# A change to a kernel

A Trainium2 kernel in Tile for eight cores. Each change is traced through the code before it is run; then its result is given, and at the end why.

## The inputs

From the reference program:

~~~python
kernel_name = 'mk_adj_ffn_d1_adj_r2_994187'
~~~

The reference program's inputs, by name, type and shape, before any split over the cores:

~~~text
x: bfloat16 [8192, 128]
adj: bfloat16 [8192, 8192]
L0_gnn_W: bfloat16 [128, 128]
L0_ffn_ln1_w: bfloat16 [128]
L0_ffn_ln2_w: bfloat16 [128]
L0_ffn_wq: bfloat16 [128, 128]
L0_ffn_wk: bfloat16 [64, 128]
L0_ffn_wv: bfloat16 [64, 128]
L0_ffn_wo: bfloat16 [128, 128]
L0_ffn_router_w: bfloat16 [8, 128]
L0_ffn_w1: bfloat16 [8, 341, 128]
L0_ffn_w2: bfloat16 [8, 128, 341]
L0_ffn_w3: bfloat16 [8, 341, 128]
~~~

## The kernel

This version passes the check below.

~~~python
from contextlib import ExitStack
import ml_dtypes
import numpy as np
import concourse.bass as bass
from concourse import mybir
F32 = mybir.dt.float32
F16 = mybir.dt.float16
BF16 = mybir.dt.bfloat16
F8 = mybir.dt.float8e4
ACTF = mybir.ActivationFunctionType
ALU = mybir.AluOpType
AXX = mybir.AxisListType.X
NT, NC, NB = 8192, 8, 8
HID, NE = 341, 8
HF = HID * NE
NK = 22
PAIRS = [(t, e) for e in range(NE) for t in range(NK) if max(128 * t, HID * e) < min(128 * t + 128, HID * e + HID)]
NP = len(PAIRS)
N_AT = 16
def input_shard_spec():
    return {}
def _tables():
    inv = 1.0 / 10000.0 ** (np.arange(0, 32, 2, dtype=np.float32) / 32)
    fr = np.outer(np.arange(NT, dtype=np.float32), inv)
    emb = np.concatenate([fr, fr], axis=-1).astype(np.float32)
    rope = np.zeros((NC, 128, NB, 2, 128), np.float32)
    for c in range(NC):
        for j, f in enumerate((np.cos, np.sin)):
            rope[c, :, :, j] = np.tile(f(emb[c::8]).T, (4, 1)).reshape(128, NB, 128)
    mask = np.zeros((NC, 128, 2, 2, 2, 32), np.float32)
    k = np.arange(128)
    key = 8 * (k % 16) + k // 16
    for c in range(NC):
        m = (key[:, None] <= 8 * np.arange(16)[None] + c).astype(np.float32)
        mask[c, :, :, 0, :, :16] = m[:, None, None]
        mask[c, :, :, 0, :, 16:] = 1.0
        mask[c, :, :, 1, :, 16:] = m[:, None, None]
    cst = np.zeros((128, NP + 2), np.float32)
    for n, (t, e) in enumerate(PAIRS):
        h = 128 * t + np.arange(128)
        cst[:, n] = 0.5 * ((h >= HID * e) & (h < HID * e + HID))
    dup = (np.arange(128) // 32) % 2
    cst[:, NP] = dup
    cst[:, NP + 1] = 1.0 - 2.0 * dup
    return rope.reshape(NC, 128, NB * 256), mask.reshape(NC, 128, 256).astype(ml_dtypes.bfloat16), cst
def _gnn_order():
    t_in = [4.3 + 1.59 * (n + 1) for n in range(4 * NB)]
    s_ok = [1e9] * NB
    free, slot, ready, left = list(range(N_AT)), {}, {}, {}
    todo = [(i, b) for i in range(NB) for b in range(NB)]
    order, t, n = [], 4.3, 0
    while n < 4 * NB or todo:
        if n < 4 * NB and t_in[n] <= t and free:
            i, q = divmod(n, 4)
            slot[i, q] = free.pop(0)
            t += 1.1
            ready[i, q] = t + 1.4
            left[i, q] = 2
            if q == 3:
                s_ok[i] = t + (7.0 if i < NB - 1 else 4.0)
            order.append(("T", i, q))
            n += 1
            continue
        for i, b in todo:
            if ready.get((i, b // 2), 1e9) <= t and s_ok[b] <= t:
                todo.remove((i, b))
                t += 0.55
                order.append(("P", i, b))
                left[i, b // 2] -= 1
                if not left[i, b // 2]:
                    free.append(slot[i, b // 2])
                break
        else:
            t += 0.05
    return order, slot
def kernel(tc, ins, outs):
    nc = tc.nc
    out = outs[0]
    rope_np, mask_np, cst_np = _tables()
    rope_d = nc.inline_tensor(rope_np, name="rope_tab")
    mask_d = nc.inline_tensor(mask_np, name="mask_tab")
    cst_d = nc.inline_tensor(cst_np, name="cst_tab")
    id_d = nc.inline_tensor(np.eye(128, dtype=np.float32), name="eye_tab")
    pid = nc.sync.partition_id()
    x_src = ins["x"][:, :].rearrange("(a p c) d -> c p a d", c=NC, p=128)[bass.ds(pid, 1)].rearrange("o p a d -> (o p) a d")
    a_src = ins["adj"][:, :].rearrange("(a p c) j -> c a p j", c=NC, p=128)[bass.ds(pid, 1)]
    rope_src = rope_d[:, :, :][bass.ds(pid, 1)].rearrange("o p (a f) -> (o p) a f", a=NB)
    out_v = out[:, :].rearrange("(a p c) d -> a p c d", p=128, c=NC)
    es = ExitStack()
    with es:
        sb = es.enter_context(tc.sbuf_pool(name="sb", bufs=1))
        wk = es.enter_context(tc.sbuf_pool(name="wk", bufs=2))
        ps = es.enter_context(tc.psum_pool(name="ps", bufs=1))
        def ps_s(shape, dt=F32, name="s"):
            return ps.tile(shape, dt, name=name, tag="s", bufs=2)
        def ps_m(shape, dt=F32, name="m"):
            return ps.tile(shape, dt, name=name, tag="m", bufs=1)
        x_bf = sb.tile([128, NB, 128], BF16, name="x_bf")
        nc.sync.dma_start(out=x_bf[:], in_=x_src)
        idf = sb.tile([128, 128], F32, name="idf")
        nc.scalar.dma_start(out=idf[:], in_=id_d[:, :])
        wg_n = sb.tile([128, 128], BF16, name="wg_n")
        nc.scalar.dma_start(out=wg_n[:], in_=ins["L0_gnn_W"][:, :])
        cst = sb.tile([128, NP + 2], F32, name="cst")
        nc.scalar.dma_start(out=cst[:], in_=cst_d[:, :])
        wq_n = sb.tile([128, 128], BF16, name="wq_n")
        nc.scalar.dma_start(out=wq_n[:], in_=ins["L0_ffn_wq"][:, :])
        wkv_n = sb.tile([128, 128], BF16, name="wkv_n")
        nc.scalar.dma_start(out=wkv_n[0:64, :], in_=ins["L0_ffn_wk"][:, :])
        nc.scalar.dma_start(out=wkv_n[64:128, :], in_=ins["L0_ffn_wv"][:, :])
        wo_n = sb.tile([128, 128], BF16, name="wo_n")
        nc.scalar.dma_start(out=wo_n[:], in_=ins["L0_ffn_wo"][:, :])
        rw_n = sb.tile([8, 128], BF16, name="rw_n")
        nc.scalar.dma_start(out=rw_n[:], in_=ins["L0_ffn_router_w"][:, :])
        ln_n = sb.tile([128, 2], BF16, name="ln_n")
        nc.scalar.dma_start(out=ln_n[:, 0:1], in_=ins["L0_ffn_ln1_w"].rearrange("(c o) -> c o", o=1))
        nc.scalar.dma_start(out=ln_n[:, 1:2], in_=ins["L0_ffn_ln2_w"].rearrange("(c o) -> c o", o=1))
        mask = sb.tile([128, 8, 32], BF16, name="mask")
        idb = sb.tile([128, 128], BF16, name="idb")
        nc.vector.tensor_copy(idb[:], idf[:])
        idh = sb.tile([128, 128], F16, name="idh")
        nc.vector.tensor_copy(idh[:], idf[:])
        mhalf = sb.tile([128, 8], F32, name="mhalf")
        nc.gpsimd.memset(mhalf[:], -0.5)
        def powm(o, i, n):
            nc.gpsimd.tensor_tensor(o, i, mhalf[:, :n], ALU.pow)
        S_all = [sb.tile([128, NC, 128], F16, name=f"S{a}") for a in range(NB)]
        S_own = [sb.tile([128, 128], F16, name=f"So{a}") for a in range(NB)]
        KV = [sb.tile([128, NC, 192], F16, name=f"KV{a}") for a in range(NB)]
        KV_own = [sb.tile([128, 192], F16, name=f"KVo{a}") for a in range(NB)]
        Kp = [sb.tile([128, 8, 128], F16, name=f"Kp{a}") for a in range(NB)]
        QT = sb.tile([128, NB, 2, 128], F16, name="QT")
        V = [sb.tile([128, 8, 2, 33], F16, name=f"V{a}") for a in range(NB)]
        for a in range(NB):
            nc.gpsimd.memset(V[a][:, :, :, 32:33], 1.0)
        dinv = sb.tile([128, NB], F32, name="dinv")
        x1 = [sb.tile([128, 128], F32, name=f"x1_{a}") for a in range(NB)]
        mvx = sb.tile([128, NB, 2], F32, name="mvx")
        rrx = sb.tile([128, NB, 2], F32, name="rrx")
        R_all = [t[:].bitcast(BF16) for t in S_all]
        lsave = sb.tile([128, NB, 4], F32, name="lsave")
        diagP = []
        for t in range(4):
            P = sb.tile([128, 2, 2, 2, 128], BF16, name=f"dP{t}")
            if t:
                nc.gpsimd.memset(P[:].rearrange("p g s h q -> p (g s h) q")[:, :, 0 : 32 * t], 0.0)
            diagP.append(P)
        shared = [t[:] for t in S_all + KV]
        cc = es.enter_context(tc.collective(replica_groups=[list(range(NC))], shared_outs=shared, sems=3 * NB))
        def allgather(dst, src, slot):
            inc = cc.remote_dma_broadcast_einops(dst, src, remote_sem=cc.sems[slot], repeat="R p f -> S p R f")
            cc.wait_inc(cc.sems[slot], inc, acquire=[dst])
        acc = [ps.tile([128, 4, 128], F32, name=f"acc{i}", tag=f"acc{i}", bufs=1) for i in range(2)]
        acc_started = [False, False]
        def acc_mm(i, lhsT, rhs):
            t = acc[i % 2]
            nc.tensor.matmul(t[:, i // 2, :], lhsT, rhs, start=not acc_started[i % 2], stop=True, skip_group_check=True)
            acc_started[i % 2] = True
        gnn = ExitStack()
        atp = gnn.enter_context(tc.sbuf_pool(name="atp", bufs=1))
        anp = gnn.enter_context(tc.sbuf_pool(name="anp", bufs=4))
        AT_slots = [atp.tile([128, 2, NC, 128], BF16, name=f"at{i}") for i in range(N_AT)]
        s32 = atp.tile([128, NB, 128], F32, name="s32")
        order, slot = _gnn_order()
        WgT = sb.tile([128, 128], BF16, name="WgT")
        pw = ps_m([128, 128], BF16)
        nc.tensor.transpose(pw[:], wg_n[:], idb[:])
        nc.vector.tensor_copy(WgT[:], pw[:])
        mv0 = sb.tile([128, NB, 2], F32, name="mv0")
        for a in range(NB):
            st = wk.tile([128, 6], F32, name="st")
            nc.vector.bn_stats(st[:], x_bf[:, a, :])
            nc.vector.bn_aggr(mv0[:, a, :], st[:])
        ve0 = sb.tile([128, NB], F32, name="ve0")
        nc.vector.tensor_scalar(ve0[:], mv0[:, :, 1], 1e-5, None, ALU.add)
        r0 = sb.tile([128, NB], F32, name="r0")
        powm(r0[:], ve0[:], NB)
        def support(a):
            ln = wk.tile([128, 128], F16, name="ln")
            nc.vector.tensor_scalar(ln[:], x_bf[:, a, :], mv0[:, a, 0:1], r0[:, a : a + 1], ALU.subtract, ALU.mult)
            pt = ps_m([128, 128], F16)
            nc.tensor.transpose(pt[:], ln[:], idh[:])
            lnT = wk.tile([128, 128], F16, name="lnT")
            nc.vector.tensor_copy(lnT[:], pt[:])
            pp = ps_m([128, 128])
            nc.tensor.matmul(pp[:], lnT[:], WgT[:], start=True, stop=True)
            nc.vector.tensor_copy(s32[:, a, :], pp[:])
        rs = {}
        def transposes(a, q):
            if q == 0:
                rs[a] = wk.tile([128, 4], F32, name="rs")
            An = anp.tile([128, 2048], BF16, name="An")
            nc.sync.dma_start(out=An[:], in_=a_src[:, a].rearrange("o p j -> (o p) j")[:, q * 2048 : q * 2048 + 2048])
            if q < 3:
                junk = wk.tile([128, 2048], BF16, name="junk", bufs=1)
                nc.scalar.activation(junk[:], An[:], ACTF.Copy, accum_out=rs[a][:, q : q + 1])
            else:
                junk = wk.tile([128, 1024], BF16, name="junk8", bufs=1)
                nc.vector.scalar_tensor_tensor(junk[:], An[:, 0:1024], 1.0, An[:, 1024:2048], ALU.mult, ALU.add, accum_out=rs[a][:, q : q + 1])
            pt = ps_s([128, 2, NC, 128], BF16)
            Av = An[:].rearrange("p (b l c) -> p b c l", b=2, c=NC)
            for b2 in range(2):
                for c in range(NC):
                    nc.tensor.transpose(pt[:, b2, c, :], Av[:, b2, c, :], idb[:])
            at = AT_slots[slot[a, q]]
            nc.vector.tensor_copy(at[:].rearrange("p b c i -> p (b c i)"), pt[:].rearrange("p b c i -> p (b c i)"))
            if q == 3:
                r3 = wk.tile([128, 1], F32, name="r3")
                nc.vector.tensor_reduce(r3[:], rs[a][:], AXX, ALU.add)
                deg = wk.tile([128, 1], F32, name="deg")
                nc.vector.tensor_scalar(deg[:], r3[:], 1.0, None, ALU.add)
                powm(dinv[:, a : a + 1], deg[:], 1)
                nc.vector.tensor_scalar(S_own[a][:], s32[:, a, :], dinv[:, a : a + 1], None, ALU.mult)
                allgather(S_all[a][:], S_own[a][:], a)
                acc_mm(a, idh[:], S_own[a][:])
        def product(i, b):
            at = AT_slots[slot[i, b // 2]]
            for c in range(NC):
                acc_mm(i, at[:, b % 2, c, :], S_all[b][:, c, :])
        lnw = sb.tile([128, 2], F32, name="lnw")
        Wn = sb.tile([128, 3, 128], BF16, name="Wn")
        Wr = sb.tile([128, 3, 128], BF16, name="Wr")
        WvT = sb.tile([128, 64], BF16, name="WvT")
        WoT = sb.tile([128, 128], BF16, name="WoT")
        RwT = sb.tile([128, 8], F32, name="RwT")
        def att_weights():
            nc.sync.dma_start(out=mask[:], in_=mask_d[:, :, :][bass.ds(pid, 1)].rearrange("o p l -> (o p) l"))
            nc.vector.tensor_copy(lnw[:], ln_n[:])
            def rot_weights(m, src):
                for u in range(2):
                    wn = Wn[:, m, :].rearrange("c (g u f d) -> c g u f d", g=2, u=2, f=2)[:, :, u]
                    wr = Wr[:, m, :].rearrange("c (g u f d) -> c g u f d", g=2, u=2, f=2)[:, :, u]
                    nc.vector.tensor_copy(wn, src)
                    nc.vector.tensor_scalar(wr[:, :, 0, :], src[:, :, 1, :], -1.0, None, ALU.mult)
                    nc.vector.tensor_copy(wr[:, :, 1, :], src[:, :, 0, :])
            pt = ps_m([128, 128], BF16)
            nc.tensor.transpose(pt[:], wq_n[:], idb[:])
            qv = pt[:].rearrange("c (g h f d) -> c h g f d", g=2, h=2, f=2)
            for h2 in range(2):
                rot_weights(h2, qv[:, h2])
            pt = ps_m([128, 128], BF16)
            nc.tensor.transpose(pt[:], wkv_n[:], idb[:])
            rot_weights(2, pt[:, 0:64].rearrange("c (g f d) -> c g f d", g=2, f=2))
            nc.vector.tensor_copy(WvT[:], pt[:, 64:128])
            pt = ps_m([128, 128], BF16)
            nc.tensor.transpose(pt[:], wo_n[:], idb[:])
            nc.vector.tensor_copy(WoT[:], pt[:])
            pt = ps_m([128, 8], BF16)
            nc.tensor.transpose(pt[:], rw_n[:], idb[0:8, 0:8])
            nc.vector.tensor_copy(RwT[:], pt[:])
        def tail(a):
            rp = wk.tile([128, 2, 128], F32, name="rp", bufs=3)
            nc.sync.dma_start(out=rp[:].rearrange("p t l -> p (t l)"), in_=rope_src[:, a])
            t1 = wk.tile([128, 128], F32, name="t1")
            nc.vector.tensor_scalar(t1[:], acc[a % 2][:, a // 2, :], dinv[:, a : a + 1], 0.0, ALU.mult, ALU.max)
            nc.vector.tensor_tensor(x1[a][:], t1[:], x_bf[:, a, :], ALU.add)
            st = wk.tile([128, 6], F32, name="st")
            nc.vector.bn_stats(st[:], x1[a][:])
            nc.vector.bn_aggr(mvx[:, a, :], st[:])
            v2 = wk.tile([128, 2], F32, name="v2")
            nc.vector.tensor_scalar(v2[:, 0:1], mvx[:, a, 1:2], 1.0 + 1e-6, 1e-11, ALU.mult, ALU.add)
            nc.vector.tensor_scalar(v2[:, 1:2], mvx[:, a, 1:2], 1e-5, None, ALU.add)
            powm(rrx[:, a, :], v2[:], 2)
            hn = wk.tile([128, 128], F32, name="hn")
            nc.vector.tensor_scalar(hn[:], x1[a][:], mvx[:, a, 0:1], rrx[:, a, 0:1], ALU.subtract, ALU.mult)
            yield
            pt = ps_m([128, 128])
            nc.tensor.transpose(pt[:], hn[:], idf[:])
            hT = wk.tile([128, 2, 128], BF16, name="hT")
            nc.vector.tensor_scalar(hT[:, 0, :], pt[:], lnw[:, 0:1], None, ALU.mult)
            nc.vector.scalar_tensor_tensor(hT[:, 1, :], pt[:], lnw[:, 0:1], hT[:, 0, :], ALU.mult, ALU.subtract)
            yield
            pn = ps_m([128, 3, 128])
            for m in range(3):
                for u in range(2):
                    nc.tensor.matmul(pn[:, m, :], Wn[:, m, :], hT[:, u, :], start=(u == 0), stop=(u == 1))
            ta = wk.tile([128, 3, 128], F32, name="ta")
            nc.vector.tensor_tensor(ta[:], pn[:], rp[:, 0:1, :].to_broadcast([128, 3, 128]), ALU.mult)
            yield
            pr = ps_m([128, 512])
            prv = pr[:, 0:384].rearrange("p (m l) -> p m l", m=3)
            for m in range(3):
                for u in range(2):
                    nc.tensor.matmul(prv[:, m, :], Wr[:, m, :], hT[:, u, :], start=(u == 0), stop=(u == 1))
            for hf in range(2):
                for u in range(2):
                    nc.tensor.matmul(pr[64 * hf : 64 * hf + 64, 384:448], WvT[:], hT[:, u, 64 * hf : 64 * hf + 64], start=(u == 0), stop=(u == 1))
            tb = wk.tile([128, 3, 128], F32, name="tb")
            nc.vector.tensor_tensor(tb[:], prv, rp[:, 1:2, :].to_broadcast([128, 3, 128]), ALU.mult)
            nc.vector.tensor_copy(KV_own[a][:, 128:192], pr[:, 384:448])
            ks = wk.tile([128, 128], F32, name="ks")
            nc.vector.tensor_tensor(ks[:], ta[:, 2, :], tb[:, 2, :], ALU.add)
            k16 = wk.tile([128, 128], F16, name="k16")
            nc.vector.tensor_scalar(k16[:], ks[:], cst[:, NP + 1 : NP + 2], None, ALU.mult)
            nc.vector.scalar_tensor_tensor(KV_own[a][:, 0:128], ks[:], cst[:, NP : NP + 1], k16[:], ALU.mult, ALU.add)
            allgather(KV[a][:], KV_own[a][:], NB + a)
            nc.vector.tensor_tensor(QT[:, a], ta[:, 0:2, :], tb[:, 0:2, :], ALU.add)
            yield
            yield
            yield
            nc.vector.tensor_copy(Kp[a][:].rearrange("p s (c r) -> p s c r", c=NC), KV[a][:, :, 0:128].rearrange("p c (s r) -> p s c r", r=16))
            vt = wk.tile([128, 4, 128], F16, name="vt")
            nc.vector.tensor_copy(vt[:].rearrange("p s (c r) -> p s c r", c=NC), KV[a][:, :, 128:192].rearrange("p c (s r) -> p s c r", r=16))
            yield
            pv = ps_m([128, 4, 128], F16)
            for t in range(4):
                nc.tensor.transpose(pv[:, t, :], vt[:, t, :], idh[:])
            for h in range(2):
                nc.vector.tensor_copy(V[a][:, 4 * h : 4 * h + 4, :, 0:32], pv[:, :, 64 * h : 64 * h + 64].rearrange("p t (g d) -> p t g d", g=2))
            yield
        late = {}
        def moe_weights():
            moe = es.enter_context(tc.sbuf_pool(name="moe", bufs=1, reuse_waits="tile"))
            mwk = es.enter_context(tc.sbuf_pool(name="mwk", bufs=2, reuse_waits="tile"))
            late["mwk"] = mwk
            late["W1T"] = W1T = moe.tile([128, NK, 128], BF16, name="W1T")
            late["W3T"] = W3T = moe.tile([128, NK, 128], BF16, name="W3T")
            late["W2T"] = W2T = moe.tile([128, NP, 128], BF16, name="W2T")
            late["R_own"] = [moe.tile([128, 128], BF16, name=f"Ro{a}") for a in range(NB)]
            wn = []
            for n in ("L0_ffn_w1", "L0_ffn_w3"):
                w = mwk.tile([128, NK, 128], BF16, name="wn", bufs=2)
                nc.gpsimd.memset(w[32:64, NK - 1, :], 0.0)
                nc.gpsimd.memset(w[64:128, NK - 1, :], 0.0)
                src = ins[n][:, :, :].rearrange("e h c -> (e h) c")
                nc.sync.dma_start(out=w[:, 0 : NK - 1, :], in_=src[0 : 128 * (NK - 1)].rearrange("(t p) c -> p t c", p=128))
                nc.sync.dma_start(out=w[0 : HF - 128 * (NK - 1), NK - 1, :], in_=src[128 * (NK - 1) :])
                wn.append(w)
            w2n = mwk.tile([128, NK * 128], BF16, name="w2n", bufs=1)
            nc.gpsimd.memset(w2n[:, HF:], 0.0)
            nc.sync.dma_start(out=w2n[:, 0:HF].rearrange("c (e h) -> c e h", e=NE), in_=ins["L0_ffn_w2"][:, :, :].rearrange("e c h -> c e h"))
            yield
            yield
            for w, WT in zip(wn, (W1T, W3T)):
                for t0 in range(0, NK, 4):
                    n = min(4, NK - t0)
                    pt = ps_m([128, 4, 128], BF16)
                    for t in range(n):
                        nc.tensor.transpose(pt[:, t, :], w[:, t0 + t, :], idb[:])
                    nc.vector.tensor_copy(WT[:, t0 : t0 + n, :], pt[:, 0:n, :])
                    yield
            for p0 in range(0, NP, 4):
                n = min(4, NP - p0)
                pt = ps_m([128, 4, 128], BF16)
                for j in range(n):
                    t = PAIRS[p0 + j][0]
                    nc.tensor.transpose(pt[:, j, :], w2n[:, 128 * t : 128 * t + 128], idb[:])
                for j in range(n):
                    nc.vector.tensor_scalar(W2T[:, p0 + j, :], pt[:, j, :], cst[:, p0 + j : p0 + j + 1], None, ALU.mult)
                yield
        fronts = {}
        def front(a):
            mwk, yb = late["mwk"], ybs[a]
            pt = ps_m([128, 128], F16)
            nc.tensor.transpose(pt[:], yb[:].rearrange("p h d -> p (h d)"), idh[:])
            yT = mwk.tile([128, 128], F16, name="yT")
            nc.vector.tensor_copy(yT[:], pt[:])
            yr = mwk.tile([128, 128], F32, name="yr")
            nc.vector.tensor_scalar(yr[:], x1[a][:], mvx[:, a, 0:1], rrx[:, a, 1:2], ALU.subtract, ALU.mult)
            yield
            po = ps_m([128, 128])
            nc.tensor.matmul(po[:], yT[:], WoT[:], start=True, stop=True)
            xa = mwk.tile([128, 128], F32, name="xa")
            nc.vector.tensor_tensor(xa[:], po[:], yr[:], ALU.add)
            sq = mwk.tile([128, 128], F32, name="sq")
            ss = mwk.tile([128, 1], F32, name="ss")
            nc.vector.scalar_tensor_tensor(sq[:], xa[:], 1.0, xa[:], ALU.mult, ALU.mult, accum_out=ss[:])
            ms = mwk.tile([128, 1], F32, name="ms")
            nc.vector.tensor_scalar(ms[:], ss[:], 1.0 / 128, 1e-6, ALU.mult, ALU.add)
            rf = mwk.tile([128, 1], F32, name="rf")
            powm(rf[:], ms[:], 1)
            base = mwk.tile([128, 128], F32, name="base")
            nc.gpsimd.tensor_tensor(base[:], xa[:], x1[a][:], ALU.add)
            fl = mwk.tile([128, 128], F32, name="fl")
            nc.vector.tensor_scalar(fl[:], xa[:], rf[:], None, ALU.mult)
            yield
            pf = ps_m([128, 128])
            nc.tensor.transpose(pf[:], fl[:], idf[:])
            fTb = mwk.tile([128, 128], F16, name="fTb")
            nc.vector.tensor_scalar(fTb[:], pf[:], lnw[:, 1:2], None, ALU.mult)
            fT = mwk.tile([128, 128], F32, name="fT")
            nc.vector.tensor_scalar(fT[:], pf[:], lnw[:, 1:2], None, ALU.mult)
            yield
            pr = ps_m([128, 8])
            nc.tensor.matmul(pr[:], fT[:], RwT[:], start=True, stop=True)
            lg = mwk.tile([128, 8], F32, name="lg")
            nc.vector.tensor_copy(lg[:], pr[:])
            m8 = mwk.tile([128, 8], F32, name="m8")
            nc.vector.max(m8[:], lg[:])
            nm = mwk.tile([128, 1], F32, name="nm")
            nc.vector.tensor_scalar(nm[:], m8[:, 0:1], -1.0, None, ALU.mult)
            yield
            ex = mwk.tile([128, 8], F32, name="ex")
            Z = mwk.tile([128, 1], F32, name="Z")
            nc.scalar.activation(ex[:], lg[:], ACTF.Exp, bias=nm[:], accum_out=Z[:])
            em = mwk.tile([128, 8], F32, name="em")
            s2_ = mwk.tile([128, 1], F32, name="s2_")
            nc.vector.scalar_tensor_tensor(em[:], lg[:], m8[:, 1:2], ex[:], ALU.is_ge, ALU.mult, accum_out=s2_[:])
            den = mwk.tile([128, 1], F32, name="den")
            nc.vector.scalar_tensor_tensor(den[:], Z[:], 1e-9, s2_[:], ALU.mult, ALU.add)
            rd = mwk.tile([128, 1], F32, name="rd")
            nc.vector.reciprocal(rd[:], den[:])
            gt = mwk.tile([128, 8], F32, name="gt")
            nc.vector.tensor_scalar(gt[:], em[:], rd[:], None, ALU.mult)
            fronts[a] = fTb, gt, base
            yield
        def experts(a):
            mwk, W1T, W3T, W2T, R_own = (late[n] for n in ("mwk", "W1T", "W3T", "W2T", "R_own"))
            fTb, gt, base = fronts[a]
            hh = [mwk.tile([128, 2, 128], BF16, name="hh", bufs=NK) for _ in range(NK // 2)]
            def act_part(n, h):
                th = mwk.tile([128, 2, 128], F32, name="th")
                nc.scalar.activation(th[:], h[:, 0:2], ACTF.Tanh, scale=0.5)
                qq = mwk.tile([128, 2, 128], F32, name="qq")
                nc.vector.scalar_tensor_tensor(qq[:], th[:], 1.0, h[:, 0:2], ALU.add, ALU.mult)
                nc.vector.tensor_tensor(hh[n][:], qq[:], h[:, 2:4], ALU.mult)
            pend = None
            for n in range(NK // 2):
                h = ps.tile([128, 4, 128], F32, name="h13", tag=f"acc{n % 2}", bufs=1)
                for j in range(2):
                    nc.tensor.matmul(h[:, j, :], W1T[:, 2 * n + j, :], fTb[:], start=True, stop=True)
                for j in range(2):
                    nc.tensor.matmul(h[:, 2 + j, :], W3T[:, 2 * n + j, :], fTb[:], start=True, stop=True)
                if pend:
                    act_part(*pend)
                pend = (n, h)
                yield
            act_part(*pend)
            yield
            prev = base
            for half in range(2):
                pm = ps_m([128, 4, 128])
                for e4 in range(4):
                    mine = [k for k in range(NP) if PAIRS[k][1] == 4 * half + e4]
                    for k in mine:
                        t = PAIRS[k][0]
                        nc.tensor.matmul(pm[:, e4, :], hh[t // 2][:, t % 2, :], W2T[:, k, :], start=(k == mine[0]), stop=(k == mine[-1]))
                for e4 in range(4):
                    e = half * 4 + e4
                    nxt = R_own[a] if e == NE - 1 else mwk.tile([128, 128], F32, name="mo")
                    nc.vector.scalar_tensor_tensor(nxt[:], pm[:, e4, :], gt[:, e : e + 1], prev[:], ALU.mult, ALU.add)
                    prev = nxt
                yield
            allgather(R_all[a], R_own[a][:], 2 * NB + a)
            nc.sync.dma_start(out=out_v[a], in_=R_all[a])
        SC = float(32.0**-0.5)
        def scores(a, s0):
            diag = s0 >= 8 * a
            q0 = 16 * (s0 - 8 * a) if diag else 0
            sc = ps_s([128, 2, 2, 2, 128])
            for s2 in range(2):
                s = s0 + s2
                for g in range(2):
                    gs = slice(64 * g, 64 * g + 64)
                    nc.tensor.matmul(sc[:, g, s2, :, q0:], Kp[s // 8][gs, s % 8, :], QT[gs, a, :, q0:], start=True, stop=True)
            P = diagP[q0 // 32] if diag else wk.tile([128, 2, 2, 2, 128], BF16, name="P", bufs=3)
            Pf = P[:].rearrange("p g s h q -> p (g s h) q")
            nc.scalar.activation(Pf[:, :, q0:], sc[:].rearrange("p g s h q -> p (g s h) q")[:, :, q0:], ACTF.Exp, scale=SC)
            if diag:
                nc.vector.tensor_tensor(Pf[:, :, q0 : q0 + 32], Pf[:, :, q0 : q0 + 32], mask[:], ALU.mult)
            return P
        ybs = {}
        cur = {}
        def values(a, s0, P):
            if s0 == 0:
                cur["O"] = ps.tile([128, 4, 33], F32, name="O", tag="o", bufs=1)
            O = cur["O"]
            for s2 in range(2):
                s = s0 + s2
                for g in range(2):
                    for h2 in range(2):
                        nc.tensor.matmul(
                            O[:, 2 * g + h2, :], P[:, g, s2, h2, :], V[s // 8][:, s % 8, g, :],
                            start=(s == 0 and g == 0 and h2 == 0), stop=True, skip_group_check=True,
                        )
            if s0 == 8 * a + 6:
                nc.vector.tensor_copy(lsave[:, a, :], O[:, :, 32])
                rl = wk.tile([128, 4], F32, name="rl")
                nc.vector.reciprocal(rl[:], lsave[:, a, :])
                yb = wk.tile([128, 4, 32], F16, name="yb", bufs=NB)
                nc.vector.tensor_tensor(yb[:], O[:, :, 0:32], rl[:].rearrange("p (h o) -> p h o", o=1).to_broadcast([128, 4, 32]), ALU.mult)
                ybs[a] = yb
        pos = 0
        emitted_tails = set()
        gens = []
        left = {i: NB for i in range(NB)}
        def gnn_step():
            nonlocal pos
            k, i, j = order[pos]
            if k == "T":
                transposes(i, j)
            else:
                product(i, j)
                left[i] -= 1
                if not left[i]:
                    gens.append(("tail", i, tail(i)))
            if pos in (3, 7, 11, 15, 19, 23, 27):
                support(1 + pos // 4)
            if pos == 30:
                att_weights()
            pos += 1
        def advance(kind):
            done = False
            for item in [it for it in gens if it[0] == kind]:
                done = True
                try:
                    next(item[2])
                except StopIteration:
                    gens.remove(item)
                    if kind == "tail":
                        emitted_tails.add(item[1])
                    else:
                        ended.add((kind, item[1]))
            return done
        ended = set()
        started = set()
        def start(kind, i, make):
            if (kind, i) not in started:
                started.add((kind, i))
                gens.append((kind, i, make()))
        def backlog():
            if pos < len(order):
                gnn_step()
            advance("tail")
        def post_step():
            if len(emitted_tails) < NB:
                return
            if ("w", 0) not in started:
                gnn.close()
                start("w", 0, moe_weights)
            advance("w")
            if ("w", 0) not in ended:
                return
            for a in range(NB):
                if a in ybs and (a == 0 or ("front", a - 1) in ended) and (a < 2 or ("experts", a - 2) in ended):
                    start("front", a, lambda: front(a))
                if ("front", a) in ended and (a == 0 or ("experts", a - 1) in ended):
                    start("experts", a, lambda: experts(a))
            advance("front")
            advance("experts")
        support(0)
        while 0 not in emitted_tails:
            backlog()
        quanta = [(a, s0) for a in range(NB) for s0 in range(0, 8 * a + 8, 2)]
        pend = []
        for a, s0 in quanta:
            while a not in emitted_tails:
                backlog()
            P = scores(a, s0)
            if len(pend) == 2:
                values(*pend.pop(0))
            pend.append((a, s0, P))
            for _ in range(2):
                backlog()
                post_step()
        for p in pend:
            values(*p)
        while ("experts", NB - 1) not in ended:
            post_step()
~~~

## The check

Each version is built for the chip and then run in the instruction-level simulator with its race detector on. The run must end, and the outputs must be finite and agree with the reference within bounds. A version can fail by a data race, a semaphore race, a deadlock, NaN or inf, wrong values, a read of memory that it has not written, or a refusal by the build. The simulator fills memory that was never written with NaN and refuses most reads of bytes that still belong to an earlier tile. Tile gives a tile its slot at its first write; tiles of one tag take their slots in the order in which the code first writes them, while other ready work may be reordered; a deadlock over slots is found when the kernel is built.

## Change 1, to the kernel above

~~~diff
--- before.py
+++ after.py
@@ -178,10 +178,12 @@
         def support(a):
             ln = wk.tile([128, 128], F16, name="ln")
             nc.vector.tensor_scalar(ln[:], x_bf[:, a, :], mv0[:, a, 0:1], r0[:, a : a + 1], ALU.subtract, ALU.mult)
+            yield "m"
             pt = ps_m([128, 128], F16)
             nc.tensor.transpose(pt[:], ln[:], idh[:])
             lnT = wk.tile([128, 128], F16, name="lnT")
             nc.vector.tensor_copy(lnT[:], pt[:])
+            yield "m"
             pp = ps_m([128, 128])
             nc.tensor.matmul(pp[:], lnT[:], WgT[:], start=True, stop=True)
             nc.vector.tensor_copy(s32[:, a, :], pp[:])
@@ -204,16 +206,18 @@
                     nc.tensor.transpose(pt[:, b2, c, :], Av[:, b2, c, :], idb[:])
             at = AT_slots[slot[a, q]]
             nc.vector.tensor_copy(at[:].rearrange("p b c i -> p (b c i)"), pt[:].rearrange("p b c i -> p (b c i)"))
-            if q == 3:
-                r3 = wk.tile([128, 1], F32, name="r3")
-                nc.vector.tensor_reduce(r3[:], rs[a][:], AXX, ALU.add)
-                deg = wk.tile([128, 1], F32, name="deg")
-                nc.vector.tensor_scalar(deg[:], r3[:], 1.0, None, ALU.add)
-                powm(dinv[:, a : a + 1], deg[:], 1)
-                nc.vector.tensor_scalar(S_own[a][:], s32[:, a, :], dinv[:, a : a + 1], None, ALU.mult)
-                allgather(S_all[a][:], S_own[a][:], a)
-                acc_mm(a, idh[:], S_own[a][:])
+        def degrees(a):
+            r3 = wk.tile([128, 1], F32, name="r3")
+            nc.vector.tensor_reduce(r3[:], rs[a][:], AXX, ALU.add)
+            deg = wk.tile([128, 1], F32, name="deg")
+            nc.vector.tensor_scalar(deg[:], r3[:], 1.0, None, ALU.add)
+            powm(dinv[:, a : a + 1], deg[:], 1)
+        def send_support(a):
+            nc.vector.tensor_scalar(S_own[a][:], s32[:, a, :], dinv[:, a : a + 1], None, ALU.mult)
+            allgather(S_all[a][:], S_own[a][:], a)
         def product(i, b):
+            if b == i:
+                acc_mm(i, idh[:], S_own[i][:])
             at = AT_slots[slot[i, b // 2]]
             for c in range(NC):
                 acc_mm(i, at[:, b % 2, c, :], S_all[b][:, c, :])
@@ -233,25 +237,36 @@
                     nc.vector.tensor_copy(wn, src)
                     nc.vector.tensor_scalar(wr[:, :, 0, :], src[:, :, 1, :], -1.0, None, ALU.mult)
                     nc.vector.tensor_copy(wr[:, :, 1, :], src[:, :, 0, :])
+            yield "m"
             pt = ps_m([128, 128], BF16)
             nc.tensor.transpose(pt[:], wq_n[:], idb[:])
-            qv = pt[:].rearrange("c (g h f d) -> c h g f d", g=2, h=2, f=2)
+            qn = wk.tile([128, 128], BF16, name="qn", bufs=1)
+            nc.vector.tensor_copy(qn[:], pt[:])
+            yield "x"
+            qv = qn[:].rearrange("c (g h f d) -> c h g f d", g=2, h=2, f=2)
             for h2 in range(2):
                 rot_weights(h2, qv[:, h2])
+                yield "m"
             pt = ps_m([128, 128], BF16)
             nc.tensor.transpose(pt[:], wkv_n[:], idb[:])
-            rot_weights(2, pt[:, 0:64].rearrange("c (g f d) -> c g f d", g=2, f=2))
-            nc.vector.tensor_copy(WvT[:], pt[:, 64:128])
+            qn = wk.tile([128, 128], BF16, name="qn", bufs=1)
+            nc.vector.tensor_copy(qn[:], pt[:])
+            yield "x"
+            rot_weights(2, qn[:, 0:64].rearrange("c (g f d) -> c g f d", g=2, f=2))
+            nc.vector.tensor_copy(WvT[:], qn[:, 64:128])
+            yield "m"
             pt = ps_m([128, 128], BF16)
             nc.tensor.transpose(pt[:], wo_n[:], idb[:])
             nc.vector.tensor_copy(WoT[:], pt[:])
+            yield "m"
             pt = ps_m([128, 8], BF16)
             nc.tensor.transpose(pt[:], rw_n[:], idb[0:8, 0:8])
             nc.vector.tensor_copy(RwT[:], pt[:])
         def tail(a):
             rp = wk.tile([128, 2, 128], F32, name="rp", bufs=3)
             nc.sync.dma_start(out=rp[:].rearrange("p t l -> p (t l)"), in_=rope_src[:, a])
-            t1 = wk.tile([128, 128], F32, name="t1")
+            yield "x"
+            t1 = wk.tile([128, 128], F32, name="t1", bufs=1)
             nc.vector.tensor_scalar(t1[:], acc[a % 2][:, a // 2, :], dinv[:, a : a + 1], 0.0, ALU.mult, ALU.max)
             nc.vector.tensor_tensor(x1[a][:], t1[:], x_bf[:, a, :], ALU.add)
             st = wk.tile([128, 6], F32, name="st")
@@ -261,22 +276,23 @@
             nc.vector.tensor_scalar(v2[:, 0:1], mvx[:, a, 1:2], 1.0 + 1e-6, 1e-11, ALU.mult, ALU.add)
             nc.vector.tensor_scalar(v2[:, 1:2], mvx[:, a, 1:2], 1e-5, None, ALU.add)
             powm(rrx[:, a, :], v2[:], 2)
+            yield "x"
             hn = wk.tile([128, 128], F32, name="hn")
             nc.vector.tensor_scalar(hn[:], x1[a][:], mvx[:, a, 0:1], rrx[:, a, 0:1], ALU.subtract, ALU.mult)
-            yield
+            yield "m"
             pt = ps_m([128, 128])
             nc.tensor.transpose(pt[:], hn[:], idf[:])
             hT = wk.tile([128, 2, 128], BF16, name="hT")
             nc.vector.tensor_scalar(hT[:, 0, :], pt[:], lnw[:, 0:1], None, ALU.mult)
             nc.vector.scalar_tensor_tensor(hT[:, 1, :], pt[:], lnw[:, 0:1], hT[:, 0, :], ALU.mult, ALU.subtract)
-            yield
+            yield "m"
             pn = ps_m([128, 3, 128])
             for m in range(3):
                 for u in range(2):
                     nc.tensor.matmul(pn[:, m, :], Wn[:, m, :], hT[:, u, :], start=(u == 0), stop=(u == 1))
             ta = wk.tile([128, 3, 128], F32, name="ta")
             nc.vector.tensor_tensor(ta[:], pn[:], rp[:, 0:1, :].to_broadcast([128, 3, 128]), ALU.mult)
-            yield
+            yield "m"
             pr = ps_m([128, 512])
             prv = pr[:, 0:384].rearrange("p (m l) -> p m l", m=3)
             for m in range(3):
@@ -295,19 +311,18 @@
             nc.vector.scalar_tensor_tensor(KV_own[a][:, 0:128], ks[:], cst[:, NP : NP + 1], k16[:], ALU.mult, ALU.add)
             allgather(KV[a][:], KV_own[a][:], NB + a)
             nc.vector.tensor_tensor(QT[:, a], ta[:, 0:2, :], tb[:, 0:2, :], ALU.add)
-            yield
-            yield
-            yield
+            yield "w"
+            yield "w"
+            yield "x"
             nc.vector.tensor_copy(Kp[a][:].rearrange("p s (c r) -> p s c r", c=NC), KV[a][:, :, 0:128].rearrange("p c (s r) -> p s c r", r=16))
             vt = wk.tile([128, 4, 128], F16, name="vt")
             nc.vector.tensor_copy(vt[:].rearrange("p s (c r) -> p s c r", c=NC), KV[a][:, :, 128:192].rearrange("p c (s r) -> p s c r", r=16))
-            yield
+            yield "m"
             pv = ps_m([128, 4, 128], F16)
             for t in range(4):
                 nc.tensor.transpose(pv[:, t, :], vt[:, t, :], idh[:])
             for h in range(2):
                 nc.vector.tensor_copy(V[a][:, 4 * h : 4 * h + 4, :, 0:32], pv[:, :, 64 * h : 64 * h + 64].rearrange("p t (g d) -> p t g d", g=2))
-            yield
         late = {}
         def moe_weights():
             moe = es.enter_context(tc.sbuf_pool(name="moe", bufs=1, reuse_waits="tile"))
@@ -329,8 +344,8 @@
             w2n = mwk.tile([128, NK * 128], BF16, name="w2n", bufs=1)
             nc.gpsimd.memset(w2n[:, HF:], 0.0)
             nc.sync.dma_start(out=w2n[:, 0:HF].rearrange("c (e h) -> c e h", e=NE), in_=ins["L0_ffn_w2"][:, :, :].rearrange("e c h -> c e h"))
-            yield
-            yield
+            yield "w"
+            yield "m"
             for w, WT in zip(wn, (W1T, W3T)):
                 for t0 in range(0, NK, 4):
                     n = min(4, NK - t0)
@@ -338,7 +353,7 @@
                     for t in range(n):
                         nc.tensor.transpose(pt[:, t, :], w[:, t0 + t, :], idb[:])
                     nc.vector.tensor_copy(WT[:, t0 : t0 + n, :], pt[:, 0:n, :])
-                    yield
+                    yield "m"
             for p0 in range(0, NP, 4):
                 n = min(4, NP - p0)
                 pt = ps_m([128, 4, 128], BF16)
@@ -347,7 +362,7 @@
                     nc.tensor.transpose(pt[:, j, :], w2n[:, 128 * t : 128 * t + 128], idb[:])
                 for j in range(n):
                     nc.vector.tensor_scalar(W2T[:, p0 + j, :], pt[:, j, :], cst[:, p0 + j : p0 + j + 1], None, ALU.mult)
-                yield
+                yield "m"
         fronts = {}
         def front(a):
             mwk, yb = late["mwk"], ybs[a]
@@ -357,7 +372,7 @@
             nc.vector.tensor_copy(yT[:], pt[:])
             yr = mwk.tile([128, 128], F32, name="yr")
             nc.vector.tensor_scalar(yr[:], x1[a][:], mvx[:, a, 0:1], rrx[:, a, 1:2], ALU.subtract, ALU.mult)
-            yield
+            yield "m"
             po = ps_m([128, 128])
             nc.tensor.matmul(po[:], yT[:], WoT[:], start=True, stop=True)
             xa = mwk.tile([128, 128], F32, name="xa")
@@ -369,18 +384,19 @@
             nc.vector.tensor_scalar(ms[:], ss[:], 1.0 / 128, 1e-6, ALU.mult, ALU.add)
             rf = mwk.tile([128, 1], F32, name="rf")
             powm(rf[:], ms[:], 1)
+            yield "x"
             base = mwk.tile([128, 128], F32, name="base")
             nc.gpsimd.tensor_tensor(base[:], xa[:], x1[a][:], ALU.add)
             fl = mwk.tile([128, 128], F32, name="fl")
             nc.vector.tensor_scalar(fl[:], xa[:], rf[:], None, ALU.mult)
-            yield
+            yield "m"
             pf = ps_m([128, 128])
             nc.tensor.transpose(pf[:], fl[:], idf[:])
             fTb = mwk.tile([128, 128], F16, name="fTb")
             nc.vector.tensor_scalar(fTb[:], pf[:], lnw[:, 1:2], None, ALU.mult)
             fT = mwk.tile([128, 128], F32, name="fT")
             nc.vector.tensor_scalar(fT[:], pf[:], lnw[:, 1:2], None, ALU.mult)
-            yield
+            yield "m"
             pr = ps_m([128, 8])
             nc.tensor.matmul(pr[:], fT[:], RwT[:], start=True, stop=True)
             lg = mwk.tile([128, 8], F32, name="lg")
@@ -389,7 +405,7 @@
             nc.vector.max(m8[:], lg[:])
             nm = mwk.tile([128, 1], F32, name="nm")
             nc.vector.tensor_scalar(nm[:], m8[:, 0:1], -1.0, None, ALU.mult)
-            yield
+            yield "x"
             ex = mwk.tile([128, 8], F32, name="ex")
             Z = mwk.tile([128, 1], F32, name="Z")
             nc.scalar.activation(ex[:], lg[:], ACTF.Exp, bias=nm[:], accum_out=Z[:])
@@ -403,7 +419,6 @@
             gt = mwk.tile([128, 8], F32, name="gt")
             nc.vector.tensor_scalar(gt[:], em[:], rd[:], None, ALU.mult)
             fronts[a] = fTb, gt, base
-            yield
         def experts(a):
             mwk, W1T, W3T, W2T, R_own = (late[n] for n in ("mwk", "W1T", "W3T", "W2T", "R_own"))
             fTb, gt, base = fronts[a]
@@ -429,12 +444,13 @@
             yield
             prev = base
             for half in range(2):
-                pm = ps_m([128, 4, 128])
+                pm = ps.tile([128, 4, 128], F32, name="pm", tag=f"acc{(half + 1) % 2}", bufs=1)
                 for e4 in range(4):
                     mine = [k for k in range(NP) if PAIRS[k][1] == 4 * half + e4]
                     for k in mine:
                         t = PAIRS[k][0]
                         nc.tensor.matmul(pm[:, e4, :], hh[t // 2][:, t % 2, :], W2T[:, k, :], start=(k == mine[0]), stop=(k == mine[-1]))
+                yield
                 for e4 in range(4):
                     e = half * 4 + e4
                     nxt = R_own[a] if e == NE - 1 else mwk.tile([128, 128], F32, name="mo")
@@ -456,9 +472,12 @@
             P = diagP[q0 // 32] if diag else wk.tile([128, 2, 2, 2, 128], BF16, name="P", bufs=3)
             Pf = P[:].rearrange("p g s h q -> p (g s h) q")
             nc.scalar.activation(Pf[:, :, q0:], sc[:].rearrange("p g s h q -> p (g s h) q")[:, :, q0:], ACTF.Exp, scale=SC)
-            if diag:
+            return P
+        def causal(s0, a, P):
+            if s0 >= 8 * a:
+                q0 = 16 * (s0 - 8 * a)
+                Pf = P[:].rearrange("p g s h q -> p (g s h) q")
                 nc.vector.tensor_tensor(Pf[:, :, q0 : q0 + 32], Pf[:, :, q0 : q0 + 32], mask[:], ALU.mult)
-            return P
         ybs = {}
         cur = {}
         def values(a, s0, P):
@@ -474,61 +493,76 @@
                             start=(s == 0 and g == 0 and h2 == 0), stop=True, skip_group_check=True,
                         )
             if s0 == 8 * a + 6:
+                finish.append((a, O))
+        finish = []
+        def normalise():
+            while finish:
+                a, O = finish.pop()
                 nc.vector.tensor_copy(lsave[:, a, :], O[:, :, 32])
                 rl = wk.tile([128, 4], F32, name="rl")
                 nc.vector.reciprocal(rl[:], lsave[:, a, :])
                 yb = wk.tile([128, 4, 32], F16, name="yb", bufs=NB)
                 nc.vector.tensor_tensor(yb[:], O[:, :, 0:32], rl[:].rearrange("p (h o) -> p h o", o=1).to_broadcast([128, 4, 32]), ALU.mult)
                 ybs[a] = yb
+        ended, started, gens = set(), set(), []
         pos = 0
-        emitted_tails = set()
-        gens = []
         left = {i: NB for i in range(NB)}
-        def gnn_step():
-            nonlocal pos
-            k, i, j = order[pos]
-            if k == "T":
-                transposes(i, j)
-            else:
-                product(i, j)
-                left[i] -= 1
-                if not left[i]:
-                    gens.append(("tail", i, tail(i)))
-            if pos in (3, 7, 11, 15, 19, 23, 27):
-                support(1 + pos // 4)
-            if pos == 30:
-                att_weights()
-            pos += 1
-        def advance(kind):
-            done = False
-            for item in [it for it in gens if it[0] == kind]:
-                done = True
-                try:
-                    next(item[2])
-                except StopIteration:
-                    gens.remove(item)
-                    if kind == "tail":
-                        emitted_tails.add(item[1])
-                    else:
-                        ended.add((kind, item[1]))
-            return done
-        ended = set()
-        started = set()
         def start(kind, i, make):
             if (kind, i) not in started:
                 started.add((kind, i))
-                gens.append((kind, i, make()))
-        def backlog():
-            if pos < len(order):
-                gnn_step()
-            advance("tail")
-        def post_step():
-            if len(emitted_tails) < NB:
+                gens.append([kind, i, make(), "x"])
+        def run(kinds, m=1):
+            for it in [it for it in gens if it[0] in kinds]:
+                if it[3] == "m":
+                    if not m:
+                        continue
+                    m -= 1
+                try:
+                    it[3] = next(it[2])
+                except StopIteration:
+                    gens.remove(it)
+                    ended.add((it[0], it[1]))
+            return m
+        late_steps = []
+        def gnn_step():
+            nonlocal pos
+            if pos == len(order):
+                return False
+            k, i, j = order[pos]
+            pos += 1
+            if k == "P":
+                product(i, j)
+                left[i] -= 1
+                return True
+            transposes(i, j)
+            for a in range(NB):
+                if a < 2 or ("sup", a - 2) in ended:
+                    start("sup", a, lambda: support(a))
+            if ("sup", NB - 1) in ended:
+                start("attw", 0, att_weights)
+            run(("sup", "attw"))
+            todo, late_steps[:] = list(late_steps), []
+            for f in todo:
+                f()
+            if j == 3:
+                degrees(i)
+                if i == NB - 1:
+                    send_support(i)
+                else:
+                    late_steps.append(lambda: send_support(i))
+            return True
+        def start_tails():
+            for a in range(NB):
+                if not left[a] and (a < 2 or ("tail", a - 2) in ended):
+                    start("tail", a, lambda: tail(a))
+        def tails():
+            return all(("tail", i) in ended for i in range(NB))
+        def posts():
+            if not tails():
                 return
             if ("w", 0) not in started:
                 gnn.close()
                 start("w", 0, moe_weights)
-            advance("w")
             if ("w", 0) not in ended:
                 return
             for a in range(NB):
@@ -536,24 +570,36 @@
                     start("front", a, lambda: front(a))
                 if ("front", a) in ended and (a == 0 or ("experts", a - 1) in ended):
                     start("experts", a, lambda: experts(a))
-            advance("front")
-            advance("experts")
-        support(0)
-        while 0 not in emitted_tails:
-            backlog()
+        es.enter_context(tc.manual_schedule(engines={mybir.EngineType.PE, mybir.EngineType.Activation, mybir.EngineType.DVE, mybir.EngineType.Pool, mybir.EngineType.SP}))
+        while ("tail", 0) not in ended:
+            gnn_step()
+            start_tails()
+            run(("tail",))
         quanta = [(a, s0) for a in range(NB) for s0 in range(0, 8 * a + 8, 2)]
         pend = []
         for a, s0 in quanta:
-            while a not in emitted_tails:
-                backlog()
+            while ("tail", a) not in ended:
+                gnn_step()
+                start_tails()
+                run(("tail",))
             P = scores(a, s0)
+            posts()
+            start_tails()
+            run(("tail", "w", "front"))
+            normalise()
+            gnn_step()
+            run(("experts",))
+            if pend:
+                causal(*pend[-1])
             if len(pend) == 2:
-                values(*pend.pop(0))
-            pend.append((a, s0, P))
-            for _ in range(2):
-                backlog()
-                post_step()
-        for p in pend:
-            values(*p)
+                s_, a_, P_ = pend.pop(0)
+                values(a_, s_, P_)
+            pend.append((s0, a, P))
+        causal(*pend[-1])
+        for s_, a_, P_ in pend:
+            values(a_, s_, P_)
+        normalise()
         while ("experts", NB - 1) not in ended:
-            post_step()
+            posts()
+            run(("w", "front"))
+            run(("experts",))
~~~

### Trace

1. Hunks in order.
   - `support` becomes a generator with two `yield "m"`; tags ln, lnT, m.
   - The `q == 3` block splits into `degrees` and `send_support`. The identity `acc_mm` moves to `product` at `b == i`. Touches rs, dinv, S_own, S_all, acc0/1.
   - `att_weights` becomes a generator; new SBUF tile `qn` (bufs=1).
   - `tail` gets more yields; `t1` becomes bufs=1.
   - `moe_weights` and `front` get labelled yields.
   - `experts`: `pm` moves from tag m to `acc{(half + 1) % 2}`, with a yield between its matmuls and its readers.
   - The mask multiply moves to `causal`; the O readout moves to `normalise`.
   - New drivers (`run`, `late_steps`, `posts`), and `tc.manual_schedule` over five engines.

2. Fixed order raises one general question: does any tile take a slot whose old tile is accessed later in program order? Dependencies otherwise point backwards in code, so a cycle needs that case. The following steps check each ring.

3. `support`. Can `send_support(a)` be emitted before s32[:, a] is written? `run(("sup","attw"))` allows one "m" step per T step.
   - T1: sup0 and sup1 write ln. T2: sup0 transposes. T3: sup0 writes s32 and ends.
   - T4: sup2 starts, sup1 transposes, sup2 writes ln in sup0's slot, whose reader was emitted at T2. T5: sup1 ends.
   - sup k ends at T(2k+3), so sup7 ends at T17. `send_support(k)` is emitted at T(4k+5): T5, T9, up to T29; k=7 goes at T32.
   
   s32 is always written first. The ln and lnT rings hold two users each.

4. Can a product with column b be emitted between T(b,3) and the deferred `send_support(b)` at T(b+1,0)? That would read unwritten S_all[b], and at b==i also S_own. `_gnn_order` sets `s_ok[i] = t + 7.0`, so a gap of 7 µs without a T is needed, hence an empty `free` for that long.
   - The 16 slots carry n=0..15. P(0,1), P(1,1), P(2,1) run after about 25.1 and free three slots before n=16.
   - T(4,3) ends near 38.0 with `free` empty. s_ok[3] is about 37.9, so P(0,3) frees a slot at once.
   - T(5,3) ends near 45.2, again empty. P(0..3,4) take 2.2, then P(4,0) and P(4,1) free a slot near 48.5: a gap of 3.3, with s_ok[5] at 52.2.
   - T(6,3) ends near 55.6; P(2,5) frees a slot one product later.
   
   No gap nears 7. For i=7 the send is immediate. The deferred sends precede their products.

5. Accumulation. `start=not acc_started[i % 2]` fires once per bank, on P(0,0) and P(1,0) or whichever comes first there. The later columns (i=2,4,6 in one bank, i=3,5,7 in the other) find clear bits and overwrite, as the Trainium skill's PSUM page states for a matmul without first_mm. In P(0,0) the identity term is now the opening matmul; in P(2,2) it adds to the running sum. Each i passes b==i exactly once, so the sum is the same.

6. `degrees(a)` directly follows T(a,3); rs has two slots and rs[a+1] arrives afterwards. dinv is written there, before `send_support` and `tail`.

7. `att_weights` starts at T18, after sup7 ended at T17. It advances once per T: mask and lnw at T18, the first qn at T19, rot at T20 and T21, wkv at T22, rot and WvT at T23, wo at T24, rw at T25. 32 T steps exist, and tail 0 needs P(0,7), which needs T32. Are the qn operands legal? It is a BF16 SBUF tile of 128 columns; slice [:, h2] is c,g,f,d like the old PSUM view. The second qn write follows all readers of the first. Space: qn adds 256 bytes, t1 gives back 512.

8. Tag m, one bank. Does any yield separate a write from its reader? pt/lnT, pp, pt/qn, pt/hT, pn/ta, pr with tb and the KV_own copy, pv/V, po/xa, pf/fT, pr/lg: each pair lies inside one segment. The only pair split by a yield is pm, which left the tag.

9. pm on the acc tags. h tiles use acc{n%2}: n=9 takes acc1, n=10 takes acc0. `act_part(9)` is emitted in trip n=10, and `act_part(10)` before the pm loop. half 0 takes acc1, already released; its four reads come after the yield. half 1 takes acc0. The next experts' n=0 takes acc0 after the half 1 reads, since `("experts", a - 1) in ended` gates the start. The original acc tiles were last read by tails 6 and 7, and `posts` returns until all tails end. PSUM stays at s 4, m 1, acc 2, o 1: eight banks.

10. Attention pipeline. The tuple is now `(s0, a, P)`; `causal(s0, a, P)` matches it, and `values(a_, s_, P_)` follows the unpack.
    - k=0: scores only. k=1: causal(0). k=2: causal(1), values(0). Middle k: causal(k-1), values(k-2), and P(k-2) was masked in trip k-1.
    - End: causal on the last, then the last two values.
    
    wk P has 3 slots; scores(k) reuses P(k-3), whose values came in trip k-1. diagP[t] recurs for the next a at least four quanta later, and its values run two after writing. The zeroed columns below 32*t remain untouched because Exp and causal start at q0.

11. O, bufs=1. values(0,6) is index 3, emitted at k=5. At k=6 `normalise()` stands before values(1,0), so the release precedes the new write. After the loop only a=7 remains, followed by `normalise()`.

12. Tails. At most two are live through `("tail", a - 2) in ended`; hn, hT, ta, vt have two slots, rp three. t1 lives in one segment. The "m" quota favours the earlier entry and cannot starve it. Kp is read after tail a ends, by the `while` before scores.

13. Front and experts. base, gt and fTb stay live until experts(a) ends; front(a+2) waits for that. mo chains through two slots, across the yield too. hh has 22 slots for 11 per block.

14. R_all aliases S_all: could a peer still read S_all[a] when this core sends R? Experts follow tail 7, which reads KV[7] from every core. A peer sends KV[7] after tail 7 reads acc[1], and its products precede that read in TensorE order. That closes the remote overwrite.

15. Could fixed queues deadlock across cores? Each core sends before it reads the gathered bytes, in the same program everywhere. `out_v[a]` on SP waits for peers whose matching send was emitted earlier. Which engine carries the cc wait is not printed; with identical order on all cores no cycle appears from any one placement.

16. `gnn.close()` runs inside `manual_schedule`, and the moe pools open after it in `es`, so they close first. How the builder treats that nesting is not printed. Names check out: `emitted_tails`, `backlog` and `advance` have no remaining users; the lambdas run at once or bind the local i.

17. Forecast: no fault found. The riskiest new access is the S_all[b] and S_own[i] read in `product` after a deferred send; it is closed by the 7.0 in `s_ok` against gaps of at most about 3.3. What remains is the unprinted behaviour of the manual schedule with pools and collectives, where a deadlock would be the likeliest failure. A pass is expected.

Verdict before the run: it passes the check (chance of passing: 80 in 100).

### Result

The version passed the check.

## Why change 1 passed

A near version deadlocked:

~~~text
concourse.bass_interp.DeadlockException: Deadlock detected!
Tile rp_1593 (needed by I-1594, InstDMACopy from kernel.py::267) is waiting for a slot of tag 'rp' (without tag= or offset=, a tile's tag is its name) of pool 'wk' (bufs=3); all of that tag's slots are held by rp_1513, rp_1535, rp_1562.
Tile m_1683 (needed by I-1684, InstMatmult from kernel.py::300) is waiting for a slot of tag 'm' (without tag= or offset=, a tile's tag is its name) of pool 'ps' (bufs=1); all of that tag's slots are held by m_1661.
[cut]
~~~

From that version to this one:

~~~diff
--- before.py
+++ after.py
@@ -534,6 +534,4 @@
                 product(i, j)
                 left[i] -= 1
-                if not left[i]:
-                    start("tail", i, lambda: tail(i))
                 return True
             transposes(i, j)
@@ -554,4 +552,8 @@
                     late_steps.append(lambda: send_support(i))
             return True
+        def start_tails():
+            for a in range(NB):
+                if not left[a] and (a < 2 or ("tail", a - 2) in ended):
+                    start("tail", a, lambda: tail(a))
         def tails():
             return all(("tail", i) in ended for i in range(NB))
@@ -572,4 +574,5 @@
         while ("tail", 0) not in ended:
             gnn_step()
+            start_tails()
             run(("tail",))
         quanta = [(a, s0) for a in range(NB) for s0 in range(0, 8 * a + 8, 2)]
@@ -578,7 +581,9 @@
             while ("tail", a) not in ended:
                 gnn_step()
+                start_tails()
                 run(("tail",))
             P = scores(a, s0)
             posts()
+            start_tails()
             run(("tail", "w", "front"))
             normalise()
~~~

The easiest place to break is the tail pipeline. `tc.manual_schedule` fixes the order on five engines, while `run(("tail",))` lets only one generator past a `yield "m"` per call. Steps marked "x" are not limited, so newly started tails write their early tiles while older ones queue for the single `m` bank.

`if not left[a] and (a < 2 or ("tail", a - 2) in ended)` keeps one tail per parity, so at most two are live. That fits `rp` (bufs=3) and the two-slot tiles `hn`, `hT` and `ta`.

The near version called `start("tail", i, ...)` as soon as `left[i]` reached zero. The message shows the pile-up: rp_1593, at least a fourth tail's tile, finds all three `rp` slots held, and m_1683 waits for m_1661.

The closing edge is cut from the message. Likely a third tail's `hn` write on the Vector queue needs a slot whose reading transpose was emitted later. That transpose needs the `m` bank, whose own reader sits behind the blocked write.

The deciding rule comes from the code and the message: under a fixed order, a new first write must not precede the last access of the tile whose slot it needs if that access is queued behind the write on its engine or waits for work that is. The near version's deadlock was found while building, so no program reached a chip. No chip run of the passing version is shown.

The trace in hindsight. The forecast was right. Step 12 decided it: it quotes the `("tail", a - 2) in ended` gate, counts at most two live tails and sets them against the slot counts. Step 17 ranked the deferred `S_all` send as riskiest instead, but the near version, which lacks that gate, is the one that deadlocked. Step 15 left open which engine carries the collective wait; `cc.wait_inc` holds none by default, and later accesses of the acquired buffers wait. Step 16 rested on unprinted pool nesting behaviour. The pass settles both doubts for build and simulator only.

To carry over. When generators are interleaved under a fixed engine order, count how many can be live at once and compare that with the slots of every tile held across a yield, especially where one step kind is rationed and another is not.
